# Query/key bias columns built by broadcast DMAs and one transpose, with the start-up order of chunk 0 (weight folding, stacking, projection, row maxima) rearranged

A Trainium2 kernel in Tile, reviewed for correctness before it was run.

## The reference

~~~python
import numpy as np
import jax
import jax.numpy as jnp
def _softmax(x, axis=-1):
    return jax.nn.softmax(x, axis=axis)
def _gelu(x):
    return jax.nn.gelu(x, approximate=True)
def _silu(x):
    return jax.nn.silu(x)
def _sigmoid(x):
    return jax.nn.sigmoid(x)
def _layernorm(x, axis=-1, eps=1e-05):
    m = jnp.mean(x, axis=axis, keepdims=True)
    v = jnp.var(x, axis=axis, keepdims=True)
    return (x - m) / jnp.sqrt(v + eps)
def _scatter_add(tgt, idx, src, axis=0):
    return tgt.at[idx].add(src)
def _segment_sum(src, seg, n):
    return jax.ops.segment_sum(src, seg, n)
kernel_name = 'mk_sandwich_d1_jaxref_r4_c457a6'
def setup_inputs(seed: int=0):
    np.random.seed(seed)
    _w = jnp.asarray
    def _L0_attn_setup():
        import jax, jax.numpy as jnp
        import numpy as np
        B, T, C, H = (2, 512, 256, 16)
        R = 32
        LORA_SCALE = 0.5
        HD = C // H
        def lora_linear(x, w, b, la, lb):
            return x @ w.T + b + LORA_SCALE * (x @ la.T @ lb.T)
        key = jax.random.key(seed)
        ks = jax.random.split(key, 8)
        std = 0.02
        return {'x': jax.random.normal(ks[0], (B, T, C), jnp.float32), 'w_attn': jax.random.normal(ks[1], (3 * C, C), jnp.float32) * std, 'b_attn': jnp.zeros((3 * C,), jnp.float32), 'la_attn': jax.random.normal(ks[2], (R, C), jnp.float32) * std, 'lb_attn': jax.random.normal(ks[3], (3 * C, R), jnp.float32) * std, 'w_proj': jax.random.normal(ks[4], (C, C), jnp.float32) * std, 'b_proj': jnp.zeros((C,), jnp.float32), 'la_proj': jax.random.normal(ks[5], (R, C), jnp.float32) * std, 'lb_proj': jax.random.normal(ks[6], (C, R), jnp.float32) * std}
    _L0_attn_in = _L0_attn_setup()
    def _L0_ffn_setup():
        import jax, jax.numpy as jnp
        import numpy as np
        GROUP = 16
        EPS = 1e-05
        def _dequant(q, scale):
            w = q.astype(jnp.float32) / 7.5 - 1.0
            return w * jnp.repeat(scale, GROUP, axis=1)
        def _qlora_linear(x, q, scale, bias, la, lb):
            w = _dequant(q, scale)
            base = jnp.einsum('btd,od->bto', x, w) + bias
            lora = jnp.einsum('btr,or->bto', jnp.einsum('btd,rd->btr', x, la), lb)
            return base + lora
        def _layernorm(x, g, b):
            mu = jnp.mean(x, axis=-1, keepdims=True)
            var = jnp.mean(jnp.square(x - mu), axis=-1, keepdims=True)
            return (x - mu) * jax.lax.rsqrt(var + EPS) * g + b
        key = jax.random.key(seed)
        ks = jax.random.split(key, 6)
        D, R, B, T = (256, 32, 8, 1024)
        x = jax.random.normal(ks[0], (B, T, D), dtype=jnp.float32)
        qweights = jax.random.randint(ks[1], (6, D, D), 0, 16, dtype=jnp.int32)
        scales = jax.random.uniform(ks[2], (6, D, D // GROUP), dtype=jnp.float32)
        biases = jax.random.normal(ks[3], (6, D), dtype=jnp.float32) * 0.02
        lora_a = jax.random.normal(ks[4], (6, R, D), dtype=jnp.float32) * 0.02
        lora_b = jax.random.normal(ks[5], (6, D, R), dtype=jnp.float32) * 0.02
        ln_gamma = jnp.ones((3, D), dtype=jnp.float32)
        ln_beta = jnp.zeros((3, D), dtype=jnp.float32)
        return {'x': x, 'qweights': qweights, 'scales': scales, 'biases': biases, 'lora_a': lora_a, 'lora_b': lora_b, 'ln_gamma': ln_gamma, 'ln_beta': ln_beta}
    _L0_ffn_in = _L0_ffn_setup()
    _d = {'L0_attn_x': _L0_attn_in['x'], 'L0_attn_w_attn': _L0_attn_in['w_attn'], 'L0_attn_b_attn': _L0_attn_in['b_attn'], 'L0_attn_la_attn': _L0_attn_in['la_attn'], 'L0_attn_lb_attn': _L0_attn_in['lb_attn'], 'L0_attn_w_proj': _L0_attn_in['w_proj'], 'L0_attn_b_proj': _L0_attn_in['b_proj'], 'L0_attn_la_proj': _L0_attn_in['la_proj'], 'L0_attn_lb_proj': _L0_attn_in['lb_proj'], 'L0_ffn_qweights': _L0_ffn_in['qweights'], 'L0_ffn_scales': _L0_ffn_in['scales'], 'L0_ffn_biases': _L0_ffn_in['biases'], 'L0_ffn_lora_a': _L0_ffn_in['lora_a'], 'L0_ffn_lora_b': _L0_ffn_in['lora_b'], 'L0_ffn_ln_gamma': _L0_ffn_in['ln_gamma'], 'L0_ffn_ln_beta': _L0_ffn_in['ln_beta']}
    _x0 = _d['L0_attn_x']
    _d['L0_attn_x'] = jax.random.normal(jax.random.fold_in(jax.random.key(seed), 1), (1, 4096, 256), dtype=_x0.dtype)
    del _x0
    return _d
def reference(L0_attn_x, L0_attn_w_attn, L0_attn_b_attn, L0_attn_la_attn, L0_attn_lb_attn, L0_attn_w_proj, L0_attn_b_proj, L0_attn_la_proj, L0_attn_lb_proj, L0_ffn_qweights, L0_ffn_scales, L0_ffn_biases, L0_ffn_lora_a, L0_ffn_lora_b, L0_ffn_ln_gamma, L0_ffn_ln_beta):
    def _L0_attn_ref(x, w_attn, b_attn, la_attn, lb_attn, w_proj, b_proj, la_proj, lb_proj):
        import jax, jax.numpy as jnp
        import numpy as np
        B, T, C, H = (2, 512, 256, 16)
        R = 32
        LORA_SCALE = 0.5
        HD = C // H
        def lora_linear(x, w, b, la, lb):
            return x @ w.T + b + LORA_SCALE * (x @ la.T @ lb.T)
        Bsz, Tlen, Cdim = x.shape
        qkv = lora_linear(x, w_attn, b_attn, la_attn, lb_attn)
        q, k, v = jnp.split(qkv, 3, axis=2)
        rs = lambda t: t.reshape(Bsz, Tlen, H, HD).transpose(0, 2, 1, 3)
        q, k, v = (rs(q), rs(k), rs(v))
        att = jnp.einsum('bhqd,bhkd->bhqk', q, k) * (1.0 / np.sqrt(HD))
        causal = jnp.tril(jnp.ones((Tlen, Tlen), dtype=bool))
        att = jnp.where(causal[None, None], att, -jnp.inf)
        att = jax.nn.softmax(att, axis=-1)
        y = jnp.einsum('bhqk,bhkd->bhqd', att, v)
        y = y.transpose(0, 2, 1, 3).reshape(Bsz, Tlen, Cdim)
        return lora_linear(y, w_proj, b_proj, la_proj, lb_proj)
    def _L0_ffn_ref(x, qweights, scales, biases, lora_a, lora_b, ln_gamma, ln_beta):
        import jax, jax.numpy as jnp
        import numpy as np
        GROUP = 16
        EPS = 1e-05
        def _dequant(q, scale):
            w = q.astype(jnp.float32) / 7.5 - 1.0
            return w * jnp.repeat(scale, GROUP, axis=1)
        def _qlora_linear(x, q, scale, bias, la, lb):
            w = _dequant(q, scale)
            base = jnp.einsum('btd,od->bto', x, w) + bias
            lora = jnp.einsum('btr,or->bto', jnp.einsum('btd,rd->btr', x, la), lb)
            return base + lora
        def _layernorm(x, g, b):
            mu = jnp.mean(x, axis=-1, keepdims=True)
            var = jnp.mean(jnp.square(x - mu), axis=-1, keepdims=True)
            return (x - mu) * jax.lax.rsqrt(var + EPS) * g + b
        h = x
        for blk in range(3):
            i0, i1 = (2 * blk, 2 * blk + 1)
            y = _qlora_linear(h, qweights[i0], scales[i0], biases[i0], lora_a[i0], lora_b[i0])
            y = _layernorm(y, ln_gamma[blk], ln_beta[blk])
            y = jax.nn.gelu(y, approximate=False)
            y = _qlora_linear(y, qweights[i1], scales[i1], biases[i1], lora_a[i1], lora_b[i1])
            h = y + h
        return h
    x = L0_attn_x
    x = x + _layernorm(_L0_attn_ref(_layernorm(x, axis=-1), L0_attn_w_attn, L0_attn_b_attn, L0_attn_la_attn, L0_attn_lb_attn, L0_attn_w_proj, L0_attn_b_proj, L0_attn_la_proj, L0_attn_lb_proj), axis=-1)
    x = x + _layernorm(_L0_ffn_ref(_layernorm(x, axis=-1), L0_ffn_qweights, L0_ffn_scales, L0_ffn_biases, L0_ffn_lora_a, L0_ffn_lora_b, L0_ffn_ln_gamma, L0_ffn_ln_beta), axis=-1)
    return x
_drawn_inputs = setup_inputs
def setup_inputs(seed=0):
    import zlib
    import numpy as np
    out = dict(_drawn_inputs(seed))
    spreads = {'L0_attn_b_attn': (0.0, 0.1),
     'L0_attn_b_proj': (0.0, 0.1),
     'L0_ffn_ln_gamma': (1.0, 0.2),
     'L0_ffn_ln_beta': (0.0, 0.1)}
    factors = {'L0_attn_la_attn': 8.0,
     'L0_attn_lb_attn': 8.0,
     'L0_attn_la_proj': 5.097,
     'L0_attn_lb_proj': 4.716,
     'L0_ffn_biases': 8.0,
     'L0_ffn_lora_a': 7.484,
     'L0_ffn_lora_b': 7.568}
    for name, (base, spread) in spreads.items():
        noise = np.random.default_rng([zlib.crc32(name.encode()), seed]).standard_normal(out[name].shape)
        drawn = base * np.exp(spread * noise) if base else spread * noise
        out[name] = jnp.asarray(drawn.astype(out[name].dtype))
    for name, factor in factors.items():
        out[name] = (out[name] * factor).astype(out[name].dtype)
    return out
~~~

## The kernel before

This version passed the check below.

~~~python
from contextlib import ExitStack
from itertools import chain
import concourse.bass as bass
import concourse.tile as tile
from concourse import mybir
from concourse._compat import with_exitstack
from concourse.bass import ds, ts
from concourse.masks import make_identity
F32 = mybir.dt.float32
I32 = mybir.dt.int32
F32R = mybir.dt.float32r
AF = mybir.ActivationFunctionType
ALU = mybir.AluOpType
AX = mybir.AxisListType
PSUM = bass.MemoryType.PSUM
DRAM = bass.MemoryType.DRAM
P = 128
NEG = -3.0e38
EPS = 1e-5
LEAD = 6
ORDER = (
    "1010451027632103021012342016023107234120431023750340511327470715263445610463206271753523"
    "640572046752142556701463746522157315674523603146543657363745465766775467"
)
@with_exitstack
def tile_layer(
    ctx: ExitStack,
    tc: tile.TileContext,
    x: bass.AP,
    w_attn_t: bass.AP,
    b_attn: bass.AP,
    la_attn: bass.AP,
    lb_attn_t: bass.AP,
    w_proj_t: bass.AP,
    b_proj: bass.AP,
    la_proj: bass.AP,
    lb_proj_t: bass.AP,
    qweights: bass.AP,
    scales: bass.AP,
    biases: bass.AP,
    lora_a: bass.AP,
    lora_b_t: bass.AP,
    ln_gamma: bass.AP,
    ln_beta: bass.AP,
    out: bass.AP,
):
    nc = tc.nc
    T, C = x.shape
    H, HD, R = 16, 16, 32
    G = H // 4
    CH = 512
    NT = CH // P
    NCH = T // CH
    NC = C // P
    NB = ln_gamma.shape[0]
    GS = C // scales.shape[2]
    VW = HD + 1
    LORA_SCALE = 0.5
    SM_SCALE = 1.0 / 4.0
    const = ctx.enter_context(tc.tile_pool(name="const", bufs=1))
    small = ctx.enter_context(tc.tile_pool(name="small", bufs=3))
    dram = ctx.enter_context(tc.tile_pool(name="dram", bufs=1, space=DRAM))
    first = ctx.enter_context(ExitStack())
    def until_phase_two(name, **where):
        return first.enter_context(tc.tile_pool(name=name, reuse_waits="tile", **where))
    prepared = until_phase_two("prepared", bufs=2)
    work = until_phase_two("work", bufs=2)
    kv = until_phase_two("kv", bufs=1)
    stacks = until_phase_two("stacks", bufs=2)
    ps_m = until_phase_two("ps_m", bufs=3, space=PSUM)
    ps_sc = until_phase_two("ps_sc", bufs=2, space=PSUM)
    ps_av = until_phase_two("ps_av", bufs=1, space=PSUM)
    def misc(name="misc"):
        return ps_m.tile([P, 512], F32, tag="one", name=name)
    def stage(shape, dtype=F32):
        return work.tile(shape, dtype, tag="stage", name="stage", bufs=3)
    ident = const.tile([P, P], F32, name="ident")
    make_identity(nc, ident)
    mask = const.tile([P, CH], F32, name="mask")
    nc.gpsimd.memset(mask, 0.0)
    nc.gpsimd.affine_select(
        out=mask[:, ds(CH - P, P)],
        in_=mask[:, ds(CH - P, P)],
        pattern=[[-1, P]],
        compare_op=ALU.is_ge,
        fill=NEG,
        base=0,
        channel_multiplier=1,
    )
    neg_half = const.tile([P, NT], F32, name="neg_half")
    nc.gpsimd.memset(neg_half, -0.5)
    maxima = [const.tile([P, NT, 2, HD * 4], F32, name=f"maxima{i}") for i in range(2)]
    for t in maxima:
        nc.gpsimd.memset(t, 0.0)
    ones = const.tile([P, 2, P], F32R, name="ones")
    xs = {}
    def load_x(ch):
        xs[ch] = prepared.tile([P, NT, C], F32, tag="x", name="x_sb")
        nc.sync.dma_start(xs[ch], x[ts(ch, CH), :].rearrange("(t p) c -> p t c", p=P))
    load_x(0)
    la_a = work.tile([R, 2, C], F32, tag="y", name="la_a", bufs=2)
    lb_a = prepared.tile([R, 4 * C], F32, tag="tok", name="lb_a")
    w_qkv = const.tile([P, NC, 3 * C], F32, name="w_qkv")
    w_p = const.tile([P, NC, C], F32, name="w_p")
    raws = [stage([P, NC, C]) for _ in range(4)]
    def load_weight(i, queue):
        src = w_proj_t if i == 3 else w_attn_t[:, ts(i, C)]
        queue.dma_start(raws[i], src.rearrange("(c p) o -> p c o", p=P))
    def fold(i, cs=range(NC)):
        for c in cs:
            ps = misc()[:, :C]
            nc.tensor.matmul(
                ps,
                lhsT=la_a[:, i // 3, ts(c, P)],
                rhs=lb_a[:, ts(i, C)],
                start=True,
                stop=True,
            )
            dst = w_p[:, c, :] if i == 3 else w_qkv[:, c, ts(i, C)]
            nc.vector.tensor_tensor(dst, ps, raws[i][:, c, :], ALU.add)
    nc.scalar.dma_start(la_a[:, 0, :], la_attn)
    nc.scalar.dma_start(lb_a[:, 0 : 3 * C], lb_attn_t)
    load_weight(0, nc.scalar)
    load_weight(1, nc.scalar)
    b_row = work.tile([1, 2 * C], F32, tag="o", name="b_row", bufs=2)
    nc.sync.dma_start(b_row, b_attn[0 : 2 * C].rearrange("(a o) -> a o", a=1))
    load_weight(2, nc.sync)
    load_x(1)
    nc.vector.tensor_scalar(la_a[:, 0, :], la_a[:, 0, :], LORA_SCALE, None, ALU.mult)
    where = const.tile([P, 2], F32, name="where")
    b_all = const.tile([P, 8], F32, name="b_all")
    b_qk, b_stack = b_all[:, :4], b_all[:, 4:]
    is_low = const.tile([P, 2], F32, name="is_low")
    b_low = const.tile([P, 4], F32, name="b_low")
    w_stack = work.tile([P, NC, 2, 2 * P], F32, tag="p", name="w_stack", bufs=5)
    b_four = work.tile([1, 4 * P], F32, tag="o", name="b_four", bufs=2)
    def four_times(engine, dst, src):
        engine.tensor_copy(
            dst.rearrange("p (h r d) -> p h r d", r=4, d=HD),
            src.rearrange("p (h r d) -> p h r d", r=1, d=HD).to_broadcast(
                [dst.shape[0], 4, 4, HD]
            ),
        )
    def stack_weights(i):
        for c in range(NC):
            four_times(nc.gpsimd, w_stack[:, c, i, :], w_qkv[:, c, ds(i * C, 4 * HD)])
    def small_constants():
        for i in range(2):
            four_times(nc.vector, b_four[:, ts(i, 2 * P)], b_row[:, ds(i * C, 4 * HD)])
        ps = misc()
        for i in range(4):
            nc.tensor.matmul(
                ps[:, i : i + 1],
                lhsT=b_row[:, ts(i, P)],
                rhs=ident[0:1, 0:1],
                start=True,
                stop=True,
            )
            nc.tensor.matmul(
                ps[:, 4 + i : 5 + i],
                lhsT=b_four[:, ts(i, P)],
                rhs=ident[0:1, 0:1],
                start=True,
                stop=True,
            )
        nc.vector.tensor_copy(b_all, ps[:, :8])
        rows = ident.rearrange("p (i m n d) -> p i m n d", m=2, n=2, d=HD)
        nc.vector.tensor_reduce(is_low[:, 0:1], rows[:, :, 1], AX.XYZ, ALU.add)
        nc.vector.tensor_reduce(is_low[:, 1:2], rows[:, :, :, 1], AX.XYZ, ALU.add)
        nc.vector.tensor_tensor(
            b_low.rearrange("p (i q) -> p i q", q=2),
            b_stack.rearrange("p (i q) -> p i q", q=2),
            is_low.rearrange("p (i q) -> p i q", q=1).to_broadcast([P, 2, 2]),
            ALU.mult,
        )
        picks = ident.rearrange("p (i q) -> p i q", i=2)
        for p in range(2):
            nc.vector.tensor_reduce(
                where[:, p : p + 1], picks[:, :, ds(2 * p, 2)], AX.XY, ALU.add
            )
        nc.vector.tensor_copy(
            ones, where.rearrange("p (a b) -> p a b", b=1).to_broadcast([P, 2, P])
        )
    b_p = const.tile([P, 1, C], F32, name="b_p")
    b_f1 = const.tile([P, NB, C], F32, name="b_f1")
    f_vecs = const.tile([P, NC, 3 * NB], F32, name="f_vecs")
    def for_phase_two():
        nc.sync.dma_start(la_a[:, 1, :], la_proj)
        nc.sync.dma_start(lb_a[:, 3 * C :], lb_proj_t)
        load_weight(3, nc.sync)
        nc.sync.dma_start(b_p[:, 0, :], b_proj.partition_broadcast(P))
        b_v = small.tile([P, NC, 1], F32, tag="b_v", name="b_v", bufs=1)
        nc.sync.dma_start(b_v[:, :, 0], b_attn[ds(2 * C, C)].rearrange("(c p) -> p c", p=P))
        for b in range(NB):
            nc.sync.dma_start(b_f1[:, b, :], biases[2 * b].partition_broadcast(P))
        f_rows = const.tile([3 * NB, C], F32, name="f_rows")
        nc.sync.dma_start(f_rows[0:NB, :], ln_gamma)
        nc.sync.dma_start(f_rows[NB : 2 * NB, :], ln_beta)
        for b in range(NB):
            nc.sync.dma_start(
                f_rows[2 * NB + b : 2 * NB + b + 1, :], biases[2 * b + 1 : 2 * b + 2, :]
            )
        yield
        nc.vector.tensor_scalar(la_a[:, 1, :], la_a[:, 1, :], LORA_SCALE, None, ALU.mult)
        for c in range(NC):
            fold(3, [c])
            yield
        rows = work.tile([P, NC, P], F32, tag="o", name="rows", bufs=2)
        nc.vector.tensor_copy(rows, b_v.to_broadcast([P, NC, P]))
        ps = misc()[:, :C]
        for c in range(NC):
            nc.tensor.matmul(
                ps, lhsT=rows[:, c, :], rhs=w_p[:, c, :], start=c == 0, stop=c == NC - 1
            )
        nc.vector.tensor_tensor(b_p[:, 0, :], b_p[:, 0, :], ps, ALU.add)
        yield
        ps = misc()
        for c in range(NC):
            nc.tensor.transpose(
                ps[:, ts(c, 3 * NB)], f_rows[:, ts(c, P)], ident[: 3 * NB, : 3 * NB]
            )
        nc.vector.tensor_copy(f_vecs.rearrange("p c n -> p (c n)"), ps[:, : NC * 3 * NB])
        yield
    w_f = [const.tile([P, NC, C], F32, name=f"w_f{i}") for i in range(2 * NB)]
    def ffn_weight(i):
        raw = stage([P, NC, C], I32)
        nc.sync.dma_start(raw, qweights[i].rearrange("(c p) d -> p c d", p=P))
        sc = small.tile([P, NC * C // GS, 1], F32, tag="sc", name="sc", bufs=2)
        for c in range(NC):
            n = C // GS
            nc.sync.dma_start(sc[:, ts(c, n), 0], scales[i, ts(c, P), :])
        lab = work.tile([R, 2, C], F32, tag="y", name="lab", bufs=2)
        nc.sync.dma_start(lab[:, 0, :], lora_a[i])
        nc.sync.dma_start(lab[:, 1, :], lora_b_t[i])
        yield
        w = stage([P, NC * C // GS, GS])
        nc.gpsimd.tensor_scalar(
            w.rearrange("p g e -> p (g e)"),
            raw.rearrange("p c d -> p (c d)"),
            1.0 / 7.5,
            -1.0,
            ALU.mult,
            ALU.add,
        )
        nc.gpsimd.tensor_tensor(w, w, sc.to_broadcast([P, NC * C // GS, GS]), ALU.mult)
        wv = w.rearrange("p (c g) e -> p c (g e)", c=NC)
        yield
        for c in range(NC):
            ps = misc()[:, :C]
            nc.tensor.matmul(
                ps, lhsT=lab[:, 0, ts(c, P)], rhs=lab[:, 1, :], start=True, stop=False
            )
            for o in range(NC):
                nc.tensor.matmul(
                    ps[:, ts(o, P)],
                    lhsT=wv[:, o, ts(c, P)],
                    rhs=ident,
                    start=False,
                    stop=o == NC - 1,
                )
            nc.scalar.copy(w_f[i][:, c, :], ps)
            yield
    def row_stats(mv, src, tiles=range(NT)):
        for t in tiles:
            st = small.tile([P, 6], F32, tag="st", name="st", bufs=4)
            nc.vector.bn_stats(st, src[:, t, :])
            nc.vector.bn_aggr(mv[:, t, :], st)
    def row_scales(mv, rstd, shift):
        nc.gpsimd.tensor_scalar(shift, mv[:, :, 1], EPS, None, ALU.add)
        nc.gpsimd.tensor_tensor(rstd, shift, neg_half, ALU.pow)
        nc.gpsimd.tensor_tensor(shift, mv[:, :, 0], rstd, ALU.mult)
        nc.gpsimd.tensor_scalar(shift, shift, -1.0, None, ALU.mult)
    def scaled(dst, src, rstd, shift, tiles=range(NT)):
        for t in tiles:
            nc.scalar.activation(
                dst[:, t, :],
                src[:, t, :],
                AF.Identity,
                bias=shift[:, t : t + 1],
                scale=rstd[:, t : t + 1],
            )
    def to_features(src, c):
        ps = misc()
        for t in range(NT):
            nc.tensor.transpose(ps[:, ts(t, P)], src[:, t, ts(c, P)], ident)
        return ps
    def tok():
        return prepared.tile([P, NT, C], F32, tag="tok", name="tok")
    vs, ys = {}, {}
    kds, qds, qss, kss = {}, {}, {}, {}
    def project(xnT, f, i, dst):
        halves = [
            prepared.tile([P, CH], F32R, tag=f"half{n}", name=f"half{n}", bufs=3) for n in range(2)
        ]
        ps = misc()
        for c in range(NC):
            nc.tensor.matmul(
                ps,
                lhsT=w_qkv[:, c, ds(i * C + f * P, P)],
                rhs=xnT[:, c, :],
                start=c == 0,
                stop=c == NC - 1,
            )
        bias = b_qk[:, 2 * i + f : 2 * i + f + 1]
        nc.scalar.activation(halves[0], ps, AF.Identity, bias=bias, scale=1.0)
        nc.vector.scalar_tensor_tensor(
            halves[1],
            ps,
            bias,
            halves[0].bitcast(F32),
            ALU.add,
            ALU.subtract,
        )
        rows = dst.rearrange("(h r d) t -> r h d t", r=4, d=HD)[:, ds(f * P // HD, P // HD)]
        for r in range(4):
            half = halves[r % 2 if i else r // 2]
            nc.sync.dma_start(rows[r].bitcast(F32), half.bitcast(F32))
    def stack(xnT, i, pair, t):
        ps = misc()
        for c in range(NC):
            nc.tensor.matmul(
                ps,
                lhsT=w_stack[:, c, i, ts(pair, P)],
                rhs=xnT[:, c, :],
                start=c == 0,
                stop=c == NC - 1,
            )
        dst = t[:, pair, :]
        at = 2 * i + pair
        nc.scalar.activation(
            dst, ps, AF.Identity, bias=b_low[:, at : at + 1], scale=is_low[:, i : i + 1]
        )
        nc.vector.scalar_tensor_tensor(
            dst,
            ps,
            b_stack[:, at : at + 1],
            dst.bitcast(F32),
            ALU.add,
            ALU.subtract,
        )
    def fetch(tag, src, g, bufs):
        t = stacks.tile([P, 2, CH], F32R, tag=tag, name=tag, bufs=bufs)
        nc.sync.dma_start(
            t.bitcast(F32), src.rearrange("(g p r) t -> g r p t", g=G, p=2)[g].bitcast(F32)
        )
        return t
    def prep(ch):
        mv = small.tile([P, NT, 2], F32, tag="mv", name="mv")
        rstd, shift = (small.tile([P, NT], F32, tag=n, name=n) for n in ("rstd", "shift"))
        pieces = [range(0, NT, 2), range(1, NT, 2)]
        for tiles in pieces:
            row_stats(mv, xs[ch], tiles)
            yield
        row_scales(mv, rstd, shift)
        xn = tok()
        for tiles in pieces:
            scaled(xn, xs[ch], rstd, shift, tiles)
            yield
        if ch and ch + 1 < NCH:
            load_x(ch + 1)
        xnT = prepared.tile([P, NC, CH], F32, tag="xnT", name="xnT")
        for c in range(NC):
            nc.scalar.copy(xnT[:, c, :], to_features(xn, c))
            yield
        qds[ch] = dram.tile([4 * C, CH], F32R, tag="qd", name="qd", bufs=3)
        kds[ch] = dram.tile([4 * C, CH], F32R, name=f"kd{ch}")
        vs[ch] = kv.tile([P, NT, H * VW + HD], F32, name=f"v{ch}")
        for f in range(NC):
            for i in range(2):
                project(xnT, f, i, (qds, kds)[i][ch])
                yield
            if ch == f == 0:
                qss[0, 0], k0 = (
                    stacks.tile([P, 2, CH], F32R, tag=tag, name=tag, bufs=bufs)
                    for tag, bufs in (("qs", 3), ("ks", 11))
                )
                kss[0, 0] = {0: k0}
                qss[0, 1], kss[0, 1] = fetch("qs", qds[0], 1, 3), {0: fetch("ks", kds[0], 1, 11)}
                for pair in range(2):
                    for i in range(2):
                        stack(xnT, i, pair, k0 if i else qss[0, 0])
                        yield
        v = vs[ch]
        heads = v[:, :, : H * VW].rearrange("p t (h e) -> p t h e", e=VW)
        nc.gpsimd.memset(heads[:, :, :, HD : HD + 1], 1.0)
        nc.gpsimd.memset(v[:, :, H * VW :], 0.0)
        for t0 in range(0, NT, 2):
            ps = misc().rearrange("p (t o) -> p t o", t=2)
            for i in range(2):
                for c in range(NC):
                    nc.tensor.matmul(
                        ps[:, i, :],
                        lhsT=xnT[:, c, ts(t0 + i, P)],
                        rhs=w_qkv[:, c, 2 * C :],
                        start=c == 0,
                        stop=c == NC - 1,
                    )
            nc.scalar.copy(
                heads[:, t0 : t0 + 2, :, 0:HD], ps.rearrange("p t (h d) -> p t h d", d=HD)
            )
            yield
    mss = {}
    groups = [(ch, g) for ch in range(NCH) for g in range(G)]
    def stacks_of(ch, g, kc):
        if (ch, g) not in qss:
            qss[ch, g], kss[ch, g] = fetch("qs", qds[ch], g, 3), {}
        if kc not in kss[ch, g]:
            kss[ch, g][kc] = fetch("ks", kds[kc], g, 11)
    def maxima_of(ch, g):
        stacks_of(ch, g, ch)
        qs, ks = qss[ch, g], kss[ch, g]
        parts = small.tile([P, NT, 4, NCH], F32, tag="parts", name="parts", bufs=2)
        order = [ch, *range(ch)]
        for kc, following in zip(order, [*order[1:], None]):
            stacks_of(ch, g, kc)
            if following is not None:
                stacks_of(ch, g, following)
            elif (ch, g) != groups[-1]:
                n = ch * G + g + 1
                stacks_of(*groups[n], groups[n][0])
            uses = [[(t, pair, 0, CH)] for t in range(NT) for pair in range(2)]
            if kc == ch:
                uses = [[(3, pair, 0, CH)] for pair in range(2)]
                uses += [[(2, pair, 0, 3 * P), (0, pair, 3 * P, P)] for pair in range(2)]
                uses += [[(1, pair, 2 * P * pair, 2 * P) for pair in range(2)]]
            for use in uses:
                pss = [misc("sc_max") for _ in range(2)]
                for t, pair, at, w in use:
                    for i in range(2):
                        rows = ds(64 * i, 64)
                        nc.tensor.matmul(
                            pss[i][:, ds(at, w)],
                            lhsT=qs[rows, pair, ts(t, P)],
                            rhs=ks[kc][rows, pair, :w],
                            start=True,
                            stop=True,
                        )
                for i, ps in enumerate(pss):
                    for t, pair, at, w in use:
                        part = parts[:, t, 2 * pair + i, kc : kc + 1]
                        if kc < ch:
                            nc.vector.tensor_reduce(part, ps, AX.X, ALU.max)
                            continue
                        masked = small.tile([P, CH], F32, tag="masked", name="masked", bufs=1)
                        nc.vector.tensor_tensor_reduce(
                            out=masked[:, :w],
                            in0=ps[:, ds(at, w)],
                            in1=mask[:, CH - w :],
                            scale=1.0,
                            scalar=NEG,
                            op0=ALU.add,
                            op1=ALU.max,
                            accum_out=part,
                        )
                if kc != max(ch - 1, 0) or use is not uses[-1]:
                    yield
        top = small.tile([P, NT, 4], F32, tag="top", name="top", bufs=2)
        nc.vector.tensor_reduce(
            top.rearrange("p t j -> p (t j)"),
            parts.rearrange("p t j k -> p (t j) k")[:, :, : ch + 1],
            AX.X,
            ALU.max,
            negate=True,
        )
        m = maxima[(ch * G + g) % 2]
        high, low = (m[:, :, :, ds(n, 2, 2)].rearrange("p t i q -> p t q i") for n in range(2))
        top = top.rearrange("p t (q i) -> p t q i", i=2)
        nc.vector.tensor_copy(high.bitcast(F32R), top)
        nc.vector.tensor_tensor(low, top, high, ALU.subtract)
        yield
    def spread_maxima(ch, g):
        m = maxima[(ch * G + g) % 2]
        ps = misc()
        for t in range(NT):
            nc.tensor.transpose(
                ps[:, ts(t, P)], m[:, t, :, :].rearrange("p i e -> p (i e)"), ident
            )
        ms = work.tile([P, CH], F32R, tag="ms", name="ms", bufs=2)
        nc.scalar.copy(ms, ps)
        mss[ch, g] = ms
    avs, outs, yds = {}, {}, {}
    def uses_of(ch):
        own = NT * ch
        uses = [[(own, pair, 0)] for pair in range(2)]
        uses += [[(own + 1, pair, 0), (own + 3, pair, 3 * P)] for pair in range(2)]
        uses += [[(own + 2, pair, 2 * P * pair) for pair in range(2)]]
        return uses + [[(kt, pair, 0)] for kt in range(own) for pair in range(2)]
    def pieces_of(ch):
        own = NT * ch
        return [[own], [own + 1, own + 3], [own + 2], *([kt] for kt in range(own))]
    def first_query(ch, kt):
        return max(0, kt - NT * ch) * P
    found = {}
    def scores(ch, g, use):
        qs, ks, ms = qss[ch, g], kss[ch, g], mss[ch, g]
        ps = ps_sc.tile([P, 2, 512], F32, tag="sc", name="sc_exp")
        for kt, pair, at in use:
            c0 = first_query(ch, kt)
            for i in range(2):
                rows = ds(64 * i, 64)
                nc.tensor.matmul(
                    ps[:, i, ds(at, CH - c0)],
                    lhsT=ks[kt // NT][rows, pair, ts(kt % NT, P)],
                    rhs=qs[rows, pair, c0:],
                    start=True,
                    stop=False,
                )
            for i in range(2):
                rows = ds(64 * i, 64)
                nc.tensor.matmul(
                    ps[:, i, ds(at, CH - c0)],
                    lhsT=ones[rows, pair, :],
                    rhs=ms[rows, c0:],
                    start=False,
                    stop=True,
                )
        pr = work.tile([P, 2, CH], F32, tag="p", name="probs", bufs=5)
        nc.scalar.activation(pr, ps, AF.Exp, scale=SM_SCALE)
        for kt, pair, at in use:
            if kt >= NT * ch:
                nc.gpsimd.affine_select(
                    out=pr[:, :, ds(at, P)],
                    in_=pr[:, :, ds(at, P)],
                    pattern=[[0, 2], [1, P]],
                    compare_op=ALU.is_ge,
                    fill=0.0,
                    base=0,
                    channel_multiplier=-1,
                )
            found[ch, g, kt, pair] = pr, at - first_query(ch, kt)
    def values(ch, g, piece):
        pieces = pieces_of(ch)
        if piece == 0:
            avs[ch, g] = ps_av.tile([P, CH], F32, tag="av", name="av")
        av = avs[ch, g]
        for kt in pieces[piece]:
            c0 = first_query(ch, kt)
            for j in range(4):
                pr, shift = found[ch, g, kt, j // 2]
                nc.tensor.matmul(
                    av[ts(j, 32), c0:],
                    lhsT=vs[kt // NT][:, kt % NT, ds((4 * g + j) * VW, 32)],
                    rhs=pr[:, j % 2, c0 + shift : CH + shift],
                    start=piece == 0,
                    stop=piece == len(pieces) - 1,
                )
        if piece == len(pieces) - 1:
            o = outs[ch, g] = work.tile([P, CH], F32, tag="o", name="o", bufs=2)
            nc.scalar.copy(o, avs.pop((ch, g)))
    def finish(ch, g):
        o = outs.pop((ch, g))
        ps = misc()
        for t in range(NT):
            nc.tensor.transpose(ps[:, ts(t, P)], o[:, ts(t, P)], ident)
        rows = ps.rearrange("p (t j e) -> p t j e", t=NT, e=32)
        rden = small.tile([P, NT, 4, 1], F32, tag="rden", name="rden", bufs=2)
        nc.vector.reciprocal(rden, rows[:, :, :, HD : HD + 1])
        if g == 0:
            ys[ch] = work.tile([P, NT, C], F32, tag="y", name="y", bufs=2)
        nc.vector.tensor_tensor(
            ys[ch][:, :, ts(g, 4 * HD)].rearrange("p t (j d) -> p t j d", d=HD),
            rows[:, :, :, 0:HD],
            rden.to_broadcast([P, NT, 4, HD]),
            ALU.mult,
        )
        if g == G - 1:
            yds[ch] = dram.tile([P, NT, C], F32, name=f"yd{ch}")
            nc.sync.dma_start(yds[ch], ys.pop(ch))
    def tail(ch, kept, work, psum):
        def banks():
            return psum.tile([P, 2, 512], F32, tag="ps", name="ps")
        def tok():
            return work.tile([P, NT, C], F32, tag="u", name="u", bufs=10)
        def features(src):
            ps = banks()
            for c in range(NC):
                for t in range(NT):
                    nc.tensor.transpose(ps[:, c, ts(t, P)], src[:, t, ts(c, P)], ident)
            return ps
        def linear(srcT, w):
            ps = banks().rearrange("p b (t o) -> p (b t) o", t=2)
            for t in range(NT):
                for c in range(NC):
                    nc.tensor.matmul(
                        ps[:, t, :],
                        lhsT=srcT[:, c, ts(t, P)],
                        rhs=w[:, c, :],
                        start=c == 0,
                        stop=c == NC - 1,
                    )
            return ps
        def norm_of(src, shift="shift"):
            mv = kept.tile([P, NT, 2], F32, tag="mv", name="mv")
            rstd, shift = (
                kept.tile([P, NT], F32, tag=name, name=name) for name in ("rstd", shift)
            )
            row_stats(mv, src)
            row_scales(mv, rstd, shift)
            return rstd, shift
        y = work.tile([P, NT, C], F32, tag="y", name="y", bufs=NCH)
        (nc.gpsimd if ch < NCH - 1 else nc.sync).dma_start(y, yds[ch])
        xt = kept.tile([P, NT, C], F32, tag="xt", name="xt")
        nc.sync.dma_start(xt, x[ts(ch, CH), :].rearrange("(t p) c -> p t c", p=P))
        yield
        yT = work.tile([P, NC, CH], F32, tag="fm", name="fm", bufs=7)
        nc.scalar.copy(yT, features(y))
        yield
        a = tok()
        nc.vector.tensor_tensor(a, linear(yT, w_p), b_p.to_broadcast([P, NT, C]), ALU.add)
        rstd, shift_a = norm_of(a, "shift_a")
        yield
        for t in range(NT):
            nc.vector.scalar_tensor_tensor(
                xt[:, t, :], a[:, t, :], rstd[:, t : t + 1], xt[:, t, :], ALU.mult, ALU.add
            )
        rstd, shift = norm_of(xt)
        yield
        h = tok()
        scaled(h, xt, rstd, shift)
        yield
        hT = kept.tile([P, NC, CH], F32, tag="hT", name="hT")
        nc.scalar.copy(hT, features(h))
        yield
        for b in range(NB):
            u = tok()
            nc.vector.tensor_tensor(
                u,
                linear(hT, w_f[2 * b]),
                b_f1[:, b : b + 1, :].to_broadcast([P, NT, C]),
                ALU.add,
            )
            rstd, shift = norm_of(u)
            yield
            scaled(u, u, rstd, shift)
            yield
            gT = work.tile([P, NC, CH], F32, tag="fm", name="fm", bufs=7)
            ps = features(u)
            for c in range(NC):
                nc.scalar.activation(
                    gT[:, c, :],
                    ps[:, c, :],
                    AF.Gelu,
                    bias=f_vecs[:, c, NB + b : NB + b + 1],
                    scale=f_vecs[:, c, b : b + 1],
                )
            yield
            ps = banks()
            for o in range(NC):
                for c in range(NC):
                    nc.tensor.matmul(
                        ps[:, o, :],
                        lhsT=w_f[2 * b + 1][:, c, ts(o, P)],
                        rhs=gT[:, c, :],
                        start=c == 0,
                        stop=c == NC - 1,
                    )
            for o in range(NC):
                nc.vector.scalar_tensor_tensor(
                    hT[:, o, :],
                    ps[:, o, :],
                    f_vecs[:, o, 2 * NB + b : 2 * NB + b + 1],
                    hT[:, o, :],
                    ALU.add,
                    ALU.add,
                )
            yield
        ps = banks().rearrange("p b (t c) -> p (b t) c", t=2)
        for t in range(NT):
            for c in range(NC):
                nc.tensor.transpose(ps[:, t, ts(c, P)], hT[:, c, ts(t, P)], ident)
        rstd, shift = norm_of(ps)
        nc.gpsimd.tensor_tensor(shift, shift, shift_a, ALU.add)
        yield
        z = tok()
        scaled(z, ps, rstd, shift)
        yield
        nc.vector.tensor_tensor(z, z, xt, ALU.add)
        nc.sync.dma_start(out[ts(ch, CH), :].rearrange("(t p) c -> p t c", p=P), z)
    def run(steps):
        for _ in steps:
            pass
    def steps_of(steps, count):
        for _ in range(count):
            next(steps, None)
    begin = [0]
    for ch, _ in groups:
        begin.append(begin[-1] + len(uses_of(ch)))
    dues = []
    for n, (ch, g) in enumerate(groups):
        since, until = (
            max(0, begin[i] - (LEAD if i > G else LEAD // 2)) if i >= 0 else 0 for i in (n - 1, n)
        )
        steps = len(uses_of(ch))
        dues += [since + i * (until - since) // steps for i in range(steps)]
    stream = chain.from_iterable(maxima_of(*group) for group in groups)
    computing = ("PE", "DVE", "Activation", "Pool")
    computing = {getattr(mybir.EngineType, e) for e in computing}
    with tc.manual_schedule(engines=computing):
        made = 0
        def maxima_until(use):
            nonlocal made
            while made < len(dues) and dues[made] <= use:
                next(stream)
                made += 1
        own, following, late = prep(0), prep(1), for_phase_two()
        small_constants()
        steps_of(own, 2)
        for i in range(2):
            fold(i)
        steps_of(own, 2)
        for i in range(2):
            stack_weights(i)
        steps_of(own, 2)
        steps_of(following, 2)
        steps_of(own, 1)
        steps_of(following, 1)
        steps_of(own, 1)
        steps_of(following, 1)
        steps_of(own, 4)
        for i, _ in enumerate(uses_of(0)):
            next(stream)
            made += 1
            if i:
                steps_of(own, 1)
            else:
                fold(2)
        steps_of(late, 1)
        spread_maxima(0, 0)
        others, count, done, until = iter(()), 0, 0, 1
        def others_of(ch):
            others, count, until = iter(()), 0, (G - 1) * len(uses_of(ch)) - 2 * LEAD
            if ch == 0:
                others, count, until = chain(following, late), 12, G * len(uses_of(ch))
            if ch + 2 < NCH:
                others, count = chain(others, prep(ch + 2)), count + 12
            if ch < 2 * NB:
                weights = ffn_weight(ch)
                if ch:
                    next(weights)
                others, count = chain(others, weights), count + (3 if ch else 4)
            return others, count, until
        every = [(n, i) for n, group in enumerate(groups) for i in range(len(uses_of(group[0])))]
        behind = []
        for turn in range(0, len(every), 2):
            ready = len(behind)
            for n, i in every[turn : turn + 2]:
                ch, g = groups[n]
                uses = uses_of(ch)
                scores(ch, g, uses[i])
                for piece, kts in enumerate(pieces_of(ch)):
                    last = max(j for j, use in enumerate(uses) if any(k[0] in kts for k in use))
                    if last == i:
                        behind.append((ch, g, piece))
            maxima_until(turn)
            for piece in behind[:ready]:
                values(*piece)
            del behind[:ready]
            maxima_until(turn + 1)
            for n, i in every[turn : turn + 2]:
                ch, g = groups[n]
                size = len(uses_of(ch))
                if g == i == 0:
                    others, count, until = others_of(ch)
                    done = 0
                if i == max(3, size - 4) and n + 1 < len(groups):
                    spread_maxima(*groups[n + 1])
                if i == 3 and n:
                    finish(*groups[n - 1])
                if i != 3 and i != size - 4:
                    now = count * min(g * size + i + 1, until) // until - done
                    done += now
                    for _ in range(now):
                        next(others, None)
        for piece in behind:
            values(*piece)
        finish(*groups[-1])
    first.close()
    def of_phase_two(name, **where):
        return ctx.enter_context(tc.tile_pool(name=name, reuse_waits="tile", **where))
    work = of_phase_two("turned", bufs=4)
    kept = of_phase_two("kept", bufs=NCH)
    psum = of_phase_two("ps", bufs=4, space=PSUM)
    steps = [tail(ch, kept, work, psum) for ch in range(NCH)]
    run(next(s) for s in steps)
    with tc.manual_schedule(engines=computing):
        for ch in ORDER:
            next(steps[int(ch)], None)
_SHAPE = (1, 4096, 256)
def kernel(**inputs):
    import concourse.bacc as bacc
    import numpy as np
    from concourse.bass_utils import run_bass_kernel_spmd
    a = {k.split("_", 2)[2]: np.asarray(v) for k, v in inputs.items()}
    given = {
        "x": a["x"].reshape(_SHAPE[1:]),
        "w_attn_t": a["w_attn"].T,
        "b_attn": a["b_attn"],
        "la_attn": a["la_attn"],
        "lb_attn_t": a["lb_attn"].T,
        "w_proj_t": a["w_proj"].T,
        "b_proj": a["b_proj"],
        "la_proj": a["la_proj"],
        "lb_proj_t": a["lb_proj"].T,
        "qweights": a["qweights"],
        "scales": a["scales"],
        "biases": a["biases"],
        "lora_a": a["lora_a"],
        "lora_b_t": a["lora_b"].transpose(0, 2, 1),
        "ln_gamma": a["ln_gamma"],
        "ln_beta": a["ln_beta"],
    }
    nc = bacc.Bacc("TRN2", target_bir_lowering=False, num_devices=1)
    arrays, args = {}, []
    for name, v in given.items():
        v = np.ascontiguousarray(v)
        arrays[f"in_{name}_dram"] = v
        args.append(
            nc.dram_tensor(
                f"in_{name}_dram", v.shape, mybir.dt.from_np(v.dtype), kind="ExternalInput"
            ).ap()
        )
    args.append(nc.dram_tensor("out_dram", _SHAPE[1:], F32, kind="ExternalOutput").ap())
    with tile.TileContext(nc) as tc:
        tile_layer(tc, *args)
    r = run_bass_kernel_spmd(nc, [arrays], core_ids=[0])
    return r.results[0]["out_dram"].reshape(_SHAPE)
~~~

## The change

The change shortens the start of the attention phase. The eight bias columns now come from an [8, 128] tile, filled by five DMAs (four of which repeat each head's bias four times) and turned by a single TensorE transpose, in place of eight one-column matmuls and two Vector copies. For chunk 0 the directly computed group-0 stacks are made before the projections that go through DRAM. The first row-maxima steps can then run while those projections and their round trip proceed.

~~~diff
--- before.py
+++ after.py
@@ -121,10 +121,18 @@
     nc.scalar.dma_start(la_a[:, 0, :], la_attn)
     nc.scalar.dma_start(lb_a[:, 0 : 3 * C], lb_attn_t)
     load_weight(0, nc.scalar)
     load_weight(1, nc.scalar)
-    b_row = work.tile([1, 2 * C], F32, tag="o", name="b_row", bufs=2)
-    nc.sync.dma_start(b_row, b_attn[0 : 2 * C].rearrange("(a o) -> a o", a=1))
+    b_rows = work.tile([8, P], F32, tag="o", name="b_rows", bufs=2)
+    nc.gpsimd.dma_start(b_rows[0:4, :], b_attn[0 : 2 * C].rearrange("(a o) -> a o", a=4))
+    for i in range(4):
+        at = i // 2 * C + i % 2 * 2 * HD
+        nc.gpsimd.dma_start(
+            b_rows[4 + i : 5 + i, :].rearrange("a (h r d) -> a h r d", h=2, r=4),
+            b_attn[ds(at, 2 * HD)]
+            .rearrange("(a h r d) -> a h r d", a=1, h=2, r=1)
+            .to_broadcast([1, 2, 4, HD]),
+        )
     load_weight(2, nc.sync)
     load_x(1)
     nc.vector.tensor_scalar(la_a[:, 0, :], la_a[:, 0, :], LORA_SCALE, None, ALU.mult)
     where = const.tile([P, 2], F32, name="where")
@@ -132,38 +140,19 @@
     b_qk, b_stack = b_all[:, :4], b_all[:, 4:]
     is_low = const.tile([P, 2], F32, name="is_low")
     b_low = const.tile([P, 4], F32, name="b_low")
     w_stack = work.tile([P, NC, 2, 2 * P], F32, tag="p", name="w_stack", bufs=5)
-    b_four = work.tile([1, 4 * P], F32, tag="o", name="b_four", bufs=2)
-    def four_times(engine, dst, src):
-        engine.tensor_copy(
-            dst.rearrange("p (h r d) -> p h r d", r=4, d=HD),
-            src.rearrange("p (h r d) -> p h r d", r=1, d=HD).to_broadcast(
-                [dst.shape[0], 4, 4, HD]
-            ),
-        )
     def stack_weights(i):
         for c in range(NC):
-            four_times(nc.gpsimd, w_stack[:, c, i, :], w_qkv[:, c, ds(i * C, 4 * HD)])
+            nc.gpsimd.tensor_copy(
+                w_stack[:, c, i, :].rearrange("p (h r d) -> p h r d", r=4, d=HD),
+                w_qkv[:, c, ds(i * C, 4 * HD)]
+                .rearrange("p (h r d) -> p h r d", r=1, d=HD)
+                .to_broadcast([P, 4, 4, HD]),
+            )
     def small_constants():
-        for i in range(2):
-            four_times(nc.vector, b_four[:, ts(i, 2 * P)], b_row[:, ds(i * C, 4 * HD)])
         ps = misc()
-        for i in range(4):
-            nc.tensor.matmul(
-                ps[:, i : i + 1],
-                lhsT=b_row[:, ts(i, P)],
-                rhs=ident[0:1, 0:1],
-                start=True,
-                stop=True,
-            )
-            nc.tensor.matmul(
-                ps[:, 4 + i : 5 + i],
-                lhsT=b_four[:, ts(i, P)],
-                rhs=ident[0:1, 0:1],
-                start=True,
-                stop=True,
-            )
+        nc.tensor.transpose(ps[:, :8], b_rows, ident[:8, :8])
         nc.vector.tensor_copy(b_all, ps[:, :8])
         rows = ident.rearrange("p (i m n d) -> p i m n d", m=2, n=2, d=HD)
         nc.vector.tensor_reduce(is_low[:, 0:1], rows[:, :, 1], AX.XYZ, ALU.add)
         nc.vector.tensor_reduce(is_low[:, 1:2], rows[:, :, :, 1], AX.XYZ, ALU.add)
@@ -364,23 +353,24 @@
             yield
         qds[ch] = dram.tile([4 * C, CH], F32R, tag="qd", name="qd", bufs=3)
         kds[ch] = dram.tile([4 * C, CH], F32R, name=f"kd{ch}")
         vs[ch] = kv.tile([P, NT, H * VW + HD], F32, name=f"v{ch}")
+        if ch == 0:
+            qss[0, 0], k0 = (
+                stacks.tile([P, 2, CH], F32R, tag=tag, name=tag, bufs=bufs)
+                for tag, bufs in (("qs", 3), ("ks", 11))
+            )
+            kss[0, 0] = {0: k0}
+            for pair in range(2):
+                for i in range(2):
+                    stack(xnT, i, pair, k0 if i else qss[0, 0])
+                    yield
         for f in range(NC):
             for i in range(2):
                 project(xnT, f, i, (qds, kds)[i][ch])
+                if ch == f == 0 and i:
+                    qss[0, 1], kss[0, 1] = fetch("qs", qds[0], 1, 3), {0: fetch("ks", kds[0], 1, 11)}
                 yield
-            if ch == f == 0:
-                qss[0, 0], k0 = (
-                    stacks.tile([P, 2, CH], F32R, tag=tag, name=tag, bufs=bufs)
-                    for tag, bufs in (("qs", 3), ("ks", 11))
-                )
-                kss[0, 0] = {0: k0}
-                qss[0, 1], kss[0, 1] = fetch("qs", qds[0], 1, 3), {0: fetch("ks", kds[0], 1, 11)}
-                for pair in range(2):
-                    for i in range(2):
-                        stack(xnT, i, pair, k0 if i else qss[0, 0])
-                        yield
         v = vs[ch]
         heads = v[:, :, : H * VW].rearrange("p t (h e) -> p t h e", e=VW)
         nc.gpsimd.memset(heads[:, :, :, HD : HD + 1], 1.0)
         nc.gpsimd.memset(v[:, :, H * VW :], 0.0)
@@ -702,29 +692,27 @@
             while made < len(dues) and dues[made] <= use:
                 next(stream)
                 made += 1
         own, following, late = prep(0), prep(1), for_phase_two()
+        steps_of(own, 2)
+        for i in range(2):
+            fold(i)
         small_constants()
         steps_of(own, 2)
         for i in range(2):
-            fold(i)
-        steps_of(own, 2)
-        for i in range(2):
             stack_weights(i)
-        steps_of(own, 2)
+        fold(2)
         steps_of(following, 2)
+        steps_of(own, 4)
+        steps_of(following, 1)
         steps_of(own, 1)
         steps_of(following, 1)
         steps_of(own, 1)
-        steps_of(following, 1)
-        steps_of(own, 4)
-        for i, _ in enumerate(uses_of(0)):
+        for _ in uses_of(0):
             next(stream)
             made += 1
-            if i:
-                steps_of(own, 1)
-            else:
-                fold(2)
+            steps_of(own, 1)
+        steps_of(own, 1)
         steps_of(late, 1)
         spread_maxima(0, 0)
         others, count, done, until = iter(()), 0, 0, 1
         def others_of(ch):
~~~

## The check

The check is the build for the chip, then a run in the instruction-level simulator with its race detector on. The run must end, and the outputs must be finite and agree with the reference within bounds. The ways it can end:

A. it passes
B. a data race: two accesses to the same memory (SBUF, PSUM or DRAM) that nothing orders, a PSUM bank conflict among them
C. a semaphore race: a wait that different increments can meet, or an increment or clear that is not ordered with a wait and can change what the wait sees
D. deadlock or hang: instructions wait on each other for ever, whether the build finds the cycle, the simulator stops, or the run times out
E. NaN or inf turns up in an output or on the way
F. wrong values: finite, but they differ from the reference by more than the check allows
G. a read of memory that was never written or still holds another tile's data, or an access out of bounds
H. the build refuses the kernel: no space, an operand or instruction that the hardware rules do not allow, or a check of the builder such as low-precision accumulation
I. the chip stops the program with an error

## The review, before the run

**Bias tile.** `b_rows[0:4, :]` takes `b_attn[0:512]` as 4×128, the same columns the old `b_row[:, ts(i, P)]` matmuls gave.
- Row 4+i starts at `i // 2 * C + i % 2 * 2 * HD`, which is 0, 32, 256, 288. It is laid out (h=2, r=4, d=16), as the old `b_four` slice was.
- All 8×128 elements are written. The destinations do not overlap, and only the sources repeat.
- `transpose(ps[:, :8], b_rows, ident[:8, :8])` has the same form as the existing `f_rows` transpose. Safe.

**Slots and order of the constants.** Tag `o` now carries one start-up tile instead of two. `w_stack` is last read by the stacks, before any `probs` tile uses tag `p`. `raws[3]` is first written in `late`, after `fold(0)` has read `raws[0]`. `fold(0)` and `fold(1)` precede `stack_weights`, and `small_constants` precedes every `stack`. Compute engines follow code order here, and the three `misc` banks are each evacuated in that order. Safe.

**Step counts of `prep(0)`.** The 16 yields are now:
- 1–2 statistics
- 3–4 scaling
- 5–6 `xnT`
- 7–10 the four `stack` calls
- 11 `project` f0 q
- 12 `project` f0 k plus the two fetches for group (0,1)
- 13–14 `project` f1
- 15–16 values

The driver takes 2+2+4+1+1 = 10 steps before `for _ in uses_of(0)`. It then takes five inside the loop and one after, 16 in all. `following` still stands at 4. The totals agree with the old ones, but the position of the fetch does not.

**Doubtful place: the first `next(stream)`.** It runs with `own` at step 10, so neither `qds[0]` nor `kds[0]` has been written by any `project`. Entering `maxima_of(0, 0)`, `stacks_of(0, 0, 0)` finds both of its entries. Then `order = [0]`, so `following` is `None`, and the `elif (ch, g) != groups[-1]` branch runs before any yield. It calls `stacks_of(*groups[n], groups[n][0])` with n = 1, that is `stacks_of(0, 1, 0)`.

`qss[0, 1]` is now assigned only in step 12, under `if ch == f == 0 and i:`. So `(ch, g) not in qss` is true, and `fetch("qs", qds[0], 1, 3)` is issued at once. `kss[0, 1]` has just been set to `{}`, so `fetch("ks", kds[0], 1, 11)` follows. Both dictionary entries exist, since the DRAM tiles were declared at step 7, and no KeyError hides the problem.

Group 1 covers rows 256–511 of the DRAM tile. Those rows are written only by `project(xnT, 0, ...)` in steps 11 and 12. A dependency tracker orders a read after earlier writes; here the writes come later in the code, so it can only make them wait for the read. Both fetches therefore read DRAM that nothing has written.

In the old version the explicit fetches were in step 9, after both f0 projections and before the stream began, so `stacks_of(0, 1, 0)` found its entries and did nothing.

**What follows if the read were tolerated.** Step 12 replaces both entries with good fetches. `maxima_of(0, 1)` starts only at the sixth `next`, so the early tiles have no consumer. They use a `qs` and a `ks` slot and release them. Final values would be right, so wrong numbers are unlikely. Refusal of the unwritten read is the expected failure; a NaN report or a scheduling stall on the unplaced tile is possible.

**Other fetches.** Group (0,2) is fetched at the sixth `next`, after steps 13–14 wrote rows 512–1023. Later chunks keep their order. Safe.

Least trust: the look-ahead in `maxima_of` against the moved fetch in `prep`.

Chances: A 8, B 2, C 1, D 6, E 8, F 2, G 66, H 6, I 1.

Forecast: G

## The result

The version produced NaN or inf.

~~~text
NonfiniteError: qd_224 has 131072 nan elements, 100%
~~~

## The repair

A later version passed the same check. Against the failing version:

~~~diff
--- before.py
+++ after.py
@@ -364,31 +364,37 @@
                 for i in range(2):
                     stack(xnT, i, pair, k0 if i else qss[0, 0])
                     yield
-        for f in range(NC):
+        def project_half(f):
             for i in range(2):
                 project(xnT, f, i, (qds, kds)[i][ch])
-                if ch == f == 0 and i:
-                    qss[0, 1], kss[0, 1] = fetch("qs", qds[0], 1, 3), {0: fetch("ks", kds[0], 1, 11)}
                 yield
-        v = vs[ch]
-        heads = v[:, :, : H * VW].rearrange("p t (h e) -> p t h e", e=VW)
-        nc.gpsimd.memset(heads[:, :, :, HD : HD + 1], 1.0)
-        nc.gpsimd.memset(v[:, :, H * VW :], 0.0)
-        for t0 in range(0, NT, 2):
-            ps = misc().rearrange("p (t o) -> p t o", t=2)
-            for i in range(2):
-                for c in range(NC):
-                    nc.tensor.matmul(
-                        ps[:, i, :],
-                        lhsT=xnT[:, c, ts(t0 + i, P)],
-                        rhs=w_qkv[:, c, 2 * C :],
-                        start=c == 0,
-                        stop=c == NC - 1,
-                    )
-            nc.scalar.copy(
-                heads[:, t0 : t0 + 2, :, 0:HD], ps.rearrange("p t (h d) -> p t h d", d=HD)
-            )
-            yield
+        def project_v():
+            v = vs[ch]
+            heads = v[:, :, : H * VW].rearrange("p t (h e) -> p t h e", e=VW)
+            nc.gpsimd.memset(heads[:, :, :, HD : HD + 1], 1.0)
+            nc.gpsimd.memset(v[:, :, H * VW :], 0.0)
+            for t0 in range(0, NT, 2):
+                ps = misc().rearrange("p (t o) -> p t o", t=2)
+                for i in range(2):
+                    for c in range(NC):
+                        nc.tensor.matmul(
+                            ps[:, i, :],
+                            lhsT=xnT[:, c, ts(t0 + i, P)],
+                            rhs=w_qkv[:, c, 2 * C :],
+                            start=c == 0,
+                            stop=c == NC - 1,
+                        )
+                nc.scalar.copy(
+                    heads[:, t0 : t0 + 2, :, 0:HD], ps.rearrange("p t (h d) -> p t h d", d=HD)
+                )
+                yield
+        yield from project_half(0)
+        if ch == 0:
+            qss[0, 1], kss[0, 1] = fetch("qs", qds[0], 1, 3), {0: fetch("ks", kds[0], 1, 11)}
+            yield from project_v()
+        yield from project_half(1)
+        if ch:
+            yield from project_v()
     mss = {}
     groups = [(ch, g) for ch in range(NCH) for g in range(G)]
     def stacks_of(ch, g, kc):
@@ -405,7 +411,7 @@
             stacks_of(ch, g, kc)
             if following is not None:
                 stacks_of(ch, g, following)
-            elif (ch, g) != groups[-1]:
+            elif groups[0] != (ch, g) != groups[-1]:
                 n = ch * G + g + 1
                 stacks_of(*groups[n], groups[n][0])
             uses = [[(t, pair, 0, CH)] for t in range(NT) for pair in range(2)]
@@ -711,9 +717,9 @@
             next(stream)
             made += 1
             steps_of(own, 1)
-        steps_of(own, 1)
         steps_of(late, 1)
         spread_maxima(0, 0)
+        steps_of(own, 1)
         others, count, done, until = iter(()), 0, 0, 1
         def others_of(ch):
             others, count, until = iter(()), 0, (G - 1) * len(uses_of(ch)) - 2 * LEAD
~~~

## Which parts matter

Each of these was run through the same check:

- only the part of the repair at lines 367 to 391 (from `for f in range(NC):`) of the failing version: produced NaN or inf, as before
- only the part of the repair at lines 408 to 408 (from `elif (ch, g) != groups[-1]:`) of the failing version: passed the check
- only the part of the repair at lines 714 to 717 (from `steps_of(own, 1)`) of the failing version: produced NaN or inf, as before

## Why

**The fault.** The change made an existing look-ahead fetch rows of a DRAM tile that no instruction had written yet. Two places act together. `prep` now fills `qss[0, 1]` only under `if ch == f == 0 and i:`, in its twelfth step. The driver starts the row-maxima stream when `own` has taken 2+2+4+1+1 = 10 steps.

**Order of events.**
- Step 7 of `own` declares `qds[0]` and `kds[0]`. Steps 7 to 10 are the four `stack` calls. No `project` has run yet.
- The first `next(stream)` enters `maxima_of(0, 0)`. There `order = [0]`, so `following` is `None`, and `elif (ch, g) != groups[-1]:` holds.
- That branch calls `stacks_of(0, 1, 0)`. `(0, 1)` is not in `qss`, so `fetch("qs", qds[0], 1, 3)` is traced, and then the `ks` fetch.
- Only afterwards does `steps_of(own, 1)` run step 11, whose `project(xnT, 0, 0, ...)` writes rows 0–511 of `qds[0]`. Step 12 does the same for `kds[0]`.

A write that comes later in the code cannot feed an earlier read. It can only be made to wait for it.

**The message.** `qd` is [1024, 512], and the fetch for one group takes 128 × 2 × 512 = 131072 elements, rows 256–511 for group 1. The tool reports `qd_224 has 131072 nan elements, 100%`. That is one whole group fetch with every element still holding the simulator's NaN fill. A `project` write into `qd` moves 8 × 16 × 512 = 65536 elements, so it does not fit the count.

Before the change the explicit fetches came at the start of step 9, after both first-half projections and before the stream began. `stacks_of(0, 1, 0)` then found its entries and did nothing.

**What the repair does.** The line that removes the fault is `elif groups[0] != (ch, g) != groups[-1]:`. Run alone, it passed. It stops the look-ahead for the first group only. Group (0, 1) is then fetched only in `prep`, after both of its projections. Its own maxima begin at the sixth `next`, after that fetch. The read of unwritten rows is no longer issued, so this is a cure and does not merely silence the check.

The restructured projection code (`project_half`, `project_v`) failed alone. It still places the explicit fetch after the second projection, and the stream still starts at step 10. Moving the last `steps_of(own, 1)` past `spread_maxima(0, 0)` also failed alone, since it touches only what follows the loop. Both reorder start-up work and neither bears on the fault.

The bias tile, its broadcast DMAs and the single transpose are unchanged in the passing one-line version. That run clears them as far as this check goes.

**Not settled.** The message names only `qd`. The matching early read of `kd0` follows from the code but no message shows it. The tool number 224 is not tied to a chunk by anything printed; the element count and the code order make that link. How the builder placed a DRAM tile that is read before it is written is not shown, only that the kernel was built and run.

## On a chip

By the code, the harm on a chip would be small: the early fetches would load whatever bytes lie in those DRAM rows, but step 12 replaces `qss[0, 1]` and `kss[0, 1]` before any matmul uses them, so the cost would be two wasted DMAs, two stack slots held for a time, and first-half projection writes that wait for those reads. Here the checker objects to a read whose data is thrown away. This rests on the code alone and was not run on a chip.

## The review in hindsight

The review found the cause exactly: the look-ahead at the first `next(stream)`, the fetch moved to step 12, and the read of rows 256–511 before any `project`. The deciding step was counting `own` to 10 before the loop and then asking what `stacks_of(0, 1, 0)` would find. It also saw that the early tiles have no consumer and that wrong values were unlikely.

It chose letter G, and the result is E. The step that went wrong is "Refusal of the unwritten read is the expected failure; a NaN report or a scheduling stall on the unplaced tile is possible." It did not separate a refusal of the unwritten read from a NaN report on these DRAM rows, which were never written and still held the simulator's NaN fill. Chunk 0's `qd` is the first tile made in the `dram` pool, so by the code no earlier tile held its bytes. That pointed to a NaN operand reported at the fetch DMA.

## What to carry to other kernels

When producers are moved later inside a generator, list every consumer that can trigger the same fetch, look-aheads included, and count the generator steps at which each first runs. A guard such as `not in qss` makes a prefetch do nothing only while the explicit fetch comes first; move that fetch and the guard issues the read itself. A read that precedes every write in code order is not made to wait for the later write, and where the memory was never written, as here, the simulator can report NaN even though the result is never used.
